# A change to a kernel

A Trainium2 kernel in raw Bass for eight cores. Each change is traced through the code before it is run; then its result is given, and at the end why.

## The inputs

From the reference program:

~~~python
kernel_name = 'mk_seq_preln_d1_jaxref_1024_bda8b1'
def setup_inputs(seed: int = 0):
    np.random.seed(seed)
    _w = jnp.asarray
    def _L0_attn_setup():
        import jax, jax.numpy as jnp
        import numpy as np
        N_HEADS = 1
        LATENT_DIM = 1024
        SCALE = 1.0 / float(np.sqrt(LATENT_DIM * N_HEADS))
        key = jax.random.key(seed)
        kx, kq, ko = jax.random.split(key, 3)
        B, S, D = (4, 4096, 1024)
        x = jax.random.normal(kx, (B, S, D), dtype=jnp.float32)
        w_qkv = jax.random.normal(kq, (3 * N_HEADS * (LATENT_DIM // N_HEADS), D), dtype=jnp.float32) * 0.02
        w_o = jax.random.normal(ko, (LATENT_DIM, N_HEADS * (LATENT_DIM // N_HEADS)), dtype=jnp.float32) * 0.02
        return {'x': x, 'w_qkv': w_qkv, 'w_o': w_o}
    _L0_attn_in = _L0_attn_setup()
    def _L0_ffn_setup():
        import jax, jax.numpy as jnp
        import numpy as np
        EPS = 1e-06
        LN_EPS = 1e-05
        def _absmean_core(W):
            gamma = jnp.mean(jnp.abs(W)) + EPS
            Ws = W / gamma
            Wq = jnp.sign(Ws) * jnp.minimum(jnp.round(jnp.abs(Ws)), 1.0)
            return (Wq, gamma)
        @jax.custom_vjp
        def absmean(W):
            return _absmean_core(W)[0]
        def _absmean_fwd(W):
            Wq, gamma = _absmean_core(W)
            return (Wq, gamma)
        def _absmean_bwd(gamma, g):
            return (g / gamma,)
        absmean.defvjp(_absmean_fwd, _absmean_bwd)
        def layernorm(x, w, b, eps=LN_EPS):
            mu = jnp.mean(x, axis=-1, keepdims=True)
            var = jnp.mean((x - mu) ** 2, axis=-1, keepdims=True)
            return (x - mu) * jax.lax.rsqrt(var + eps) * w + b
        key = jax.random.key(seed)
        k1, k2, k3 = jax.random.split(key, 3)
        d, h = (1024, 4096)
        B, T = (8, 2048)
        return {'x': jax.random.normal(k1, (B, T, d), jnp.float32), 'W_fc': jax.random.normal(k2, (h, d), jnp.float32), 'ln_w': jnp.ones((h,), jnp.float32), 'ln_b': jnp.zeros((h,), jnp.float32), 'W_proj': jax.random.normal(k3, (d, h), jnp.float32)}
    _L0_ffn_in = _L0_ffn_setup()
    _d = {
        "L0_attn_x": _L0_attn_in["x"],
        "L0_attn_w_qkv": _L0_attn_in["w_qkv"],
        "L0_attn_w_o": _L0_attn_in["w_o"],
        "L0_ffn_W_fc": _L0_ffn_in["W_fc"],
        "L0_ffn_ln_w": _L0_ffn_in["ln_w"],
        "L0_ffn_ln_b": _L0_ffn_in["ln_b"],
        "L0_ffn_W_proj": _L0_ffn_in["W_proj"],
    }
    _x0 = _d["L0_attn_x"]
    _d["L0_attn_x"] = jax.random.normal(jax.random.fold_in(jax.random.key(seed), 1), (16, 2048, 1024), dtype=_x0.dtype)
    del _x0
    return _d
~~~

## The kernel

This version passes the check below. Parts that the changes do not touch are left out, as marked.

~~~python
import numpy as np
import concourse.bass as bass
import concourse.mybir as mybir
from concourse.bass_utils import run_bass_kernel_spmd
from contextlib import ExitStack
F32 = mybir.dt.float32
I32 = mybir.dt.int32
BF16 = mybir.dt.bfloat16
F16 = mybir.dt.float16
F8 = mybir.dt.float8e4
AX = mybir.AxisListType.X
OP = mybir.AluOpType
AF = mybir.ActivationFunctionType
NCORES = 8
NT = 4096
D = 1024
H = 4096
NB = 8
NJ = 32
EPS = 1e-5
QEPS = 1e-6
INV_H = 1.0 / 4096.0
INV_W = 1.0 / float(D * H)
LSCALE = 1024.0
XO = list(range(4, 16)) + list(range(4))
SCAN0, SCAN1 = 1, 26
def scan_pairs(j):
    if not SCAN0 <= j < SCAN1:
        return []
    n = SCAN1 - SCAN0
    return list(range(16 * (j - SCAN0) // n, 16 * (j - SCAN0 + 1) // n))
J_GP = 27
J_QP = 29
N_QP0 = NJ - J_QP
LA = 4
K_V = (0, 8, 10, 12, 14)
K_ABS = 8
def build_nc():
    nc = bass.Bass("TRN2", target_bir_lowering=False)
    dx = nc.dram_tensor("x", [NT, D], F32, kind="ExternalInput").ap()
    dwv = nc.dram_tensor("wv", [D, D], F32, kind="ExternalInput").ap()
    dwo = nc.dram_tensor("wo", [D, D], F32, kind="ExternalInput").ap()
    dwf = nc.dram_tensor("wf", [16, 128, 2048], F32, kind="ExternalInput").ap()
    dwp = nc.dram_tensor("wp", [H, D], F32, kind="ExternalInput").ap()
    dlnw = nc.dram_tensor("lnw", [128, 32], F32, kind="ExternalInput").ap()
    dlnb = nc.dram_tensor("lnb", [128, 32], F32, kind="ExternalInput").ap()
    dident = nc.dram_tensor("ident", [128, 128], F32, kind="ExternalInput").ap()
    dout = nc.dram_tensor("out", [NT, D], F32, kind="ExternalOutput").ap()
    xg = dx.rearrange("(g p) d -> g p d", p=128)
    og = dout.rearrange("(g p) d -> g p d", p=128)
    wvg = dwv.rearrange("(c p) d -> c p d", p=128)
    wog = dwo.rearrange("(c p) d -> c p d", p=128)
    wpg = dwp.rearrange("(j p) d -> j p d", p=128)
    es = ExitStack()
    ps = lambda n, w: es.enter_context(nc.psum_tensor(n, [128, w], F32))
    sem = lambda n: es.enter_context(nc.semaphore(n))
    top = [(nc.sbuf_base + 31) // 32 * 32]
    def at(n, shape, dt, offset):
        return nc.alloc_sbuf_tensor_at(n, shape, dt, offset=offset)
    def new(n, shape, dt, nbytes):
        o = top[0]
        top[0] += (nbytes + 31) // 32 * 32
        return at(n, shape, dt, o)
    with es:
        big = top[0]
        top[0] += 131072
        WF = at("WF", [128, NJ, D], F32, big)
        WO1 = at("WO1", [128, 4, D], F32, big + 114688)
        G = at("G", [128, NJ, 2, 512], F16, big)
        QP = at("QP", [128, NJ, D], F8, big + 65536)
        hi32 = big + 98304
        U = at("U", [128, D], F32, hi32)
        AV = [at(f"AV{k}", [128, D], F32, hi32 + 4096 * (1 + k)) for k in range(2)]
        ATT1 = at("ATT1", [128, D], F32, hi32 + 12288)
        XE = [at(f"XE{k}", [128, D], F32, hi32 + 16384 + 4096 * k) for k in range(2)]
        HLm = [at(f"HL{k}", [128, 2, D], F16, hi32 + 24576 + 4096 * k) for k in range(2)]
        wv_at = top[0]
        QF = new("QF", [128, NJ, D], F8, 32768)
        WV = at("WV", [128, 8, D], F32, wv_at)
        lt_at = top[0]
        LT = new("LT", [128, 2, 8, 512], F16, 16384)
        WO0 = at("WO0", [128, 4, D], F32, lt_at)
        XRT = new("XR", [128, 4, D], F32, 16384)
        XR = [XRT[:, k, :] for k in range(4)]
        XR2 = [XRT[:, 2 * k:2 * k + 2, :].rearrange("p k d -> p (k d)") for k in range(2)]
        XS = [at(f"XS{n}", [128, D], F32, wv_at + 4096 * n) for n in range(8)]
        XS += [at(f"XS{8 + n}", [128, D], F32, lt_at + 4096 * n) for n in range(4)] + XR
        ATT0 = new("ATT0", [128, D], F32, 4096)
        s_at = top[0]
        S1 = new("S1", [128, 512], F32, 2048)
        S2 = new("S2", [128, 512], F32, 2048)
        gt_at = top[0]
        GT = [new(f"GT{k}", [128, 512], F32, 2048) for k in range(2)]
        i16_at = top[0]
        GSQ = new("GSQ", [128, 512], F32, 2048)
        split = at("split", [128, 32], F32, i16_at + 512)
        ident16 = at("ident16", [128, 128], F16, i16_at)
        HL0 = [at("HLa", [128, 2, D], F16, gt_at), at("HLb", [128, 2, D], F16, s_at)]
        HL = lambda gr: (HL0 if gr < 4 else HLm)[gr % 2]
        ATT = [ATT0, ATT1]
        lnw = new("lnw_c", [128, 32], F32, 128)
        lnb = new("lnb_c", [128, 32], F32, 128)
        LW = new("LW", [128, NJ, 6], BF16, 384)
        ident = new("ident_c", [128, 128], F32, 512)
        small = new("small", [128, 156], F32, 624)
        _c = [0]
        def cols(n):
            a = _c[0]
            _c[0] += n
            return small[:, a:a + n]
        one = cols(1); selu = cols(1); selv = cols(1)
        mx = cols(1); icc = cols(1); cc = cols(1)
        bnp = cols(24); mv1 = cols(8); mv2 = cols(8)
        ve = cols(4); rc1 = cols(4); r1 = cols(4); nb1 = cols(4)
        rc2 = cols(4); r2 = cols(4); nb2 = cols(4)
        vcol = cols(8); acol = cols(8); kcol = cols(1)
        pscan = cols(32)
        gsum = cols(1); tf = cols(1); tp = cols(1)
        m3 = cols(4); t3 = cols(4); rc3 = cols(4); r3 = cols(4); r3c = cols(4); nmr = cols(4)
        FB = ps("FB", 2048)
        PB = ps("PB", 2048)
        F = [FB[:, 512 * k:512 * k + 512] for k in range(4)]
        P = [PB[:, 1024 * k:1024 * k + 1024] for k in range(2)]
        d_cfg = sem("d_cfg")
        d_ring = [sem(f"d_ring{k}") for k in range(4)]
        d_x = [sem(f"d_x{k}") for k in range(12)]
        d_wv = [sem(f"d_wv{k}") for k in range(4)]
        d_wo = [sem(f"d_wo{k}") for k in range(4)]
        d_wf = [sem(f"d_wf{k}") for k in range(16)]
        d_tr = [sem(f"d_tr{k}") for k in range(2)]
        d_xe = [sem(f"d_xe{k}") for k in range(2)]
        d_out = [sem(f"d_out{k}") for k in range(2)]
        v_cfg = sem("v_cfg"); v_mx = sem("v_mx"); v_lw = sem("v_lw")
        v_rc1 = sem("v_rc1"); v_v = sem("v_v"); v_a = sem("v_a"); v_wa = sem("v_wa"); v_att = sem("v_att")
        v_rc2 = sem("v_rc2"); v_l = sem("v_l"); v_lo = sem("v_lo")
        v_gf = sem("v_gf"); v_tf = sem("v_tf"); v_qf = sem("v_qf")
        v_gp = sem("v_gp"); v_tp = sem("v_tp"); v_qp = sem("v_qp")
        v_hi = sem("v_hi"); v_s2 = sem("v_s2"); v_g = sem("v_g"); v_ev = sem("v_ev"); v_i16 = sem("v_i16")
        v_uv = sem("v_uv"); v_uvs = sem("v_uvs")
        v_rc3 = sem("v_rc3"); v_pf = sem("v_pf"); v_rest = sem("v_rest")
        v_rc4 = sem("v_rc4"); v_nb4 = sem("v_nb4"); v_acc = sem("v_acc")
        a_r1 = sem("a_r1"); a_r2 = sem("a_r2"); a_hi = sem("a_hi"); a_r3 = sem("a_r3")
        a_scf = sem("a_scf"); a_sf = sem("a_sf"); a_scp = sem("a_scp"); a_sp = sem("a_sp")
        a_gelu = sem("a_gelu"); a_sq = sem("a_sq")
        a_r4 = sem("a_r4"); a_l4 = sem("a_l4")
        a_ev = sem("a_ev")
        p_tr = sem("p_tr"); p_mx = sem("p_mx"); p_sv = sem("p_sv"); p_vb = sem("p_vb"); p_ab = sem("p_ab")
        p_gf = sem("p_gf"); p_gp = sem("p_gp"); p_fc = sem("p_fc"); p_proj = sem("p_proj")
        p_stat = sem("p_stat"); p_uv = sem("p_uv"); p_uvs = sem("p_uvs"); p_svb = sem("p_svb")
        ring = []
        for b in range(1, NB):
# ... lines 152 to 154 left out
            if b == 3:
                ring += [("wa", n) for n in range(16)]
        at_ring = {what: 68 + m for m, what in enumerate(ring)}
        def landed(r):
            return d_ring[r % 4], 16 * (r // 4 + 1)
        def released(m):
            what, n = ring[m]
            if what == "ln2":
                return v_lo, n + 1
            if what == "att":
                return v_acc, n + 1
            return v_wa, 16 + n + 1
        block = es.enter_context(nc.Block())
        @block.sync
        def _(sync):
            sync.dma_start(out=ident[:], in_=dident[:]).then_inc(d_cfg, 16)
            sync.dma_start(out=lnw[:], in_=dlnw[:]).then_inc(d_cfg, 16)
            sync.dma_start(out=lnb[:], in_=dlnb[:]).then_inc(d_cfg, 16)
            for n in range(16):
                if n < 12:
                    sync.dma_start(out=XS[n][:], in_=xg[XO[n], :, :]).then_inc(d_x[n], 16)
                else:
                    sync.dma_start(out=XS[n][:], in_=xg[XO[n], :, :]).then_inc(d_ring[n - 12], 16)
            for k in range(4):
# ... lines 179 to 181 left out
            for k in range(4):
                WO, h = (WO0, k) if k < 2 else (WO1, k - 2)
                if k < 2:
                    sync.wait_ge(p_sv, 2 * k + 10)
# ... lines 186 to 192 left out
            def transposes(gr):
                sync.wait_ge(v_lo, gr + 1)
                for s in range(2):
                    sync.dma_start_transpose(out=LT[:, s, :, 128 * (gr % 4):128 * (gr % 4) + 128],
                                             in_=HL(gr)[:, s, :]).then_inc(d_tr[gr % 2], 16)
            for t in range(32):
                if t < 4:
                    sync.wait_ge(v_lo, t + 1)
                else:
                    sync.wait_ge(a_scp, (t - 4) // 2 + 1)
                r = 4 + t
                sync.dma_start(out=XR[r % 4][:], in_=wpg[t, :, :]).then_inc(d_ring[r % 4], 16)
            for u in range(32):
                if u < 4:
                    sync.wait_ge(a_scp, 15 + u // 2)
                else:
                    sync.wait_ge(v_qp, u - 3)
# ... lines 210 to 259 left out
        def _(scalar):
            def sign_f(j, n=1):
                if j == 0:
                    scalar.wait_ge(v_tf, 1)
                scalar.activation(out=QF[:, j:j + n, :], in_=WF[:, j:j + n, :], func=AF.Sign, saturate=False,
                                  bias=tf).then_inc(a_sf, n)
            def sign_p(u):
                s, v = landed(36 + u)
                scalar.wait_ge(s, v)
                if u == 0:
                    scalar.wait_ge(v_tp, 1)
                scalar.activation(out=QP[:, u, :], in_=XR[(36 + u) % 4][:], func=AF.Sign, saturate=False,
                                  bias=tp).then_inc(a_sp, 1)
            def ln2(b):
                scalar.wait_ge(v_rc2, b + 1)
                scalar.activation(out=r2, in_=rc2, func=AF.Sqrt, scale=LSCALE * LSCALE).then_inc(a_r2, 1)
                for g in range(4):
                    gr = 4 * b + g
                    r = at_ring[("ln2", gr)]
                    scalar.wait_ge(v_l, gr + 1)
                    if gr >= 6:
                        scalar.wait_ge(d_tr[gr % 2], 32 * (gr // 2 - 2))
                    scalar.activation(out=HL(gr)[:, 0, :], in_=XR[r % 4][:], func=AF.Copy).then_inc(a_hi, 1)
            def stats(b):
                scalar.wait_ge(v_rc3, b + 1)
                scalar.activation(out=r3, in_=rc3, func=AF.Sqrt).then_inc(a_r3, 1)
            def abs_f(k):
                if k in K_V:
                    return
                n = k - sum(v < k for v in K_V)
                scalar.wait_ge(d_wf[k], 16)
                if n >= 1:
                    scalar.wait_ge(a_scf, n)
                if k < 15:
                    scalar.activation(out=PB[:].rearrange("p (j d) -> p j d", j=2), in_=WF[:, 2 * k:2 * k + 2, :],
                                      func=AF.Abs, accum_out=pscan[:, k:k + 1]).then_inc(a_scf, 1)
                else:
                    scalar.activation(out=P[0], in_=WF[:, 31, :], func=AF.Abs,
                                      accum_out=pscan[:, 16:17]).then_inc(a_scf, 1)
            def hi_0(g):
                scalar.wait_ge(v_l, g + 1)
                if g >= 2:
                    scalar.wait_ge(p_tr, 4 * (g - 2) + 4)
                scalar.activation(out=HL(g)[:, 0, :], in_=XR[g][:], func=AF.Copy).then_inc(a_hi, 1)
            def evict_hi(g):
                for h in range(2):
                    u = 4 * g + h
                    scalar.wait_ge(p_tr, u + 1)
                    scalar.activation(out=LT[:, 0, 4 * h:4 * h + 4, 128 * g:128 * g + 128],
                                      in_=F[u % 3].rearrange("p (c t) -> p c t", t=128),
                                      func=AF.Copy).then_inc(a_ev, 1)
            scalar.preload_act_table(AF.Sqrt)
            for q in range(8):
                k = 2 * (q % 2)
                scalar.wait_ge(v_rc1, q + 1)
                scalar.activation(out=r1[:, k:k + 2], in_=rc1[:, k:k + 2], func=AF.Sqrt).then_inc(a_r1, 1)
            for k in range(K_ABS):
                abs_f(k)
            scalar.wait_ge(v_rc2, 1)
            scalar.activation(out=r2, in_=rc2, func=AF.Sqrt, scale=LSCALE * LSCALE).then_inc(a_r2, 1)
            hi_0(0)
            hi_0(1)
            evict_hi(0)
            hi_0(2)
            evict_hi(1)
            hi_0(3)
            evict_hi(2)
            evict_hi(3)
            for k in range(K_ABS, 16):
                abs_f(k)
            scalar.preload_act_table(AF.Gelu)
            for j in range(LA):
                sign_f(j)
            for b in range(NB):
                for j in range(NJ):
                    c = NJ * b + j
                    if b == 0 and j % 2 == 0 and j + LA < NJ:
                        sign_f(j + LA, 2)
                    scalar.wait_ge(p_fc, c + 1)
                    if c >= 2:
                        scalar.wait_ge(v_g, c - 1)
                    scalar.activation(out=GT[c % 2][:], in_=F[j % 4], func=AF.Gelu,
                                      scale=1.0 / LSCALE).then_inc(a_gelu, 1)
                    if c >= 1:
                        scalar.wait_ge(v_s2, c)
                    scalar.wait_ge(a_gelu, c + 1)
                    scalar.activation(out=GSQ[:], in_=GT[c % 2][:], func=AF.Square).then_inc(a_sq, 1)
                    if b == 0:
                        for k in scan_pairs(j):
                            for t in (2 * k, 2 * k + 1):
                                s, v = landed(4 + t)
                                scalar.wait_ge(s, v)
                            if k >= 1:
                                scalar.wait_ge(a_scp, k)
                            scalar.activation(out=PB[:], in_=XR2[k % 2], func=AF.Abs,
                                              accum_out=pscan[:, k:k + 1]).then_inc(a_scp, 1)
                        if j >= J_QP:
                            if j == J_QP:
                                scalar.wait_ge(v_qf, 24)
                            sign_p(j - J_QP)
                if b == 0:
                    for u in range(N_QP0, NJ):
                        sign_p(u)
                scalar.preload_act_table(AF.Sqrt)
                if b == 0:
                    stats(0)
                    ln2(1)
                else:
                    if b + 1 < NB:
                        ln2(b + 1)
                    stats(b)
                if b == 1:
                    for q in range(4):
                        scalar.wait_ge(v_rc4, q + 1)
                        scalar.activation(out=r1, in_=rc1, func=AF.Sqrt).then_inc(a_r4, 1)
                        scalar.wait_ge(v_nb4, q + 1)
                        scalar.wait_ge(a_r4, q + 1)
                        for g in range(4):
                            r = at_ring[("att", 4 * q + g)]
                            scalar.activation(out=XR[r % 4][:], in_=XR[r % 4][:], func=AF.Identity,
                                              scale=r1[:, g:g + 1], bias=nb1[:, g:g + 1]).then_inc(a_l4, 1)
                if b + 1 < NB:
                    scalar.preload_act_table(AF.Gelu)
        @block.tensor
        def _(tensor):
            def spread(col, out, signal):
                last = None
                for c in range(8):
                    last = tensor.matmul(out=out[:, 128 * c:128 * c + 128],
                                         lhsT=col[:, c:c + 1].to_broadcast([128, 128]),
                                         rhs=ident[:], start=True, stop=True, skip_group_check=True)
                last.then_inc(signal, 1)
            def sums(b):
                last = None
                for q in range(4):
                    for k, S in enumerate((S1, S2)):
                        last = tensor.matmul(out=F[2][:, 2 * q + k:2 * q + k + 1],
                                             lhsT=S[:, 128 * q:128 * q + 128], rhs=one,
                                             start=True, stop=True, skip_group_check=True)
                last.then_inc(p_stat, 1)
            ones = one.to_broadcast([128, 128])
            tensor.wait_ge(d_cfg, 48)
            tensor.wait_ge(v_mx, 1)
# ... lines 403 to 420 left out
            for g in range(4):
                for sp in range(2):
                    for h in range(2):
                        u = 4 * g + 2 * sp + h
                        if h == 0 and sp == 0:
                            tensor.wait_ge(a_hi, g + 1)
                        if h == 0 and sp == 1:
                            tensor.wait_ge(v_lo, g + 1)
                        if u >= 3:
                            w = u - 3
                            if w // 2 % 2 == 0:
                                tensor.wait_ge(a_ev, 2 * (w // 4) + w % 2 + 1)
                            else:
                                tensor.wait_ge(v_ev, 2 * (w // 4) + w % 2 + 1)
                        last = None
                        for c in range(4):
                            d = 4 * h + c
# ... lines 438 to 441 left out
            tensor.wait_ge(v_gf, 1)
            tensor.matmul(out=F[3][:, 0:1], lhsT=ones, rhs=gsum, start=True, stop=True).then_inc(p_gf, 1)
            for b in range(NB):
                for j in range(NJ):
                    c = NJ * b + j
                    if j == 0:
                        if b == 0:
                            tensor.wait_ge(a_ev, 8)
                            tensor.wait_ge(v_ev, 8)
                        else:
                            for k in range(2):
                                tensor.wait_ge(d_tr[k], 64 * b)
                        if b == 1:
                            tensor.wait_ge(v_uvs, 1)
                            tensor.wait_ge(v_pf, 3)
                        if b == 3:
                            tensor.wait_ge(v_att, 2)
                    if j == 2 and b >= 1:
                        tensor.wait_ge(v_rc3, b)
                    if b == 0:
                        tensor.wait_ge(v_qf, j + 1)
                    if c >= 4:
                        tensor.wait_ge(a_gelu, c - 3)
                    last = None
                    for d in range(8):
                        for s in range(2):
                            last = tensor.matmul(out=F[j % 4], lhsT=QF[:, j, 128 * d:128 * d + 128],
                                                 rhs=LT[:, s, d, :],
                                                 start=(d == 0 and s == 0), stop=(d == 7 and s == 1))
                    last.then_inc(p_fc, 1)
                    if b == 0 and j == J_GP:
                        tensor.wait_ge(v_gp, 1)
                        tensor.matmul(out=PB[:, 2044:2045], lhsT=ones, rhs=gsum,
                                      start=True, stop=True).then_inc(p_gp, 1)
                if b == 0:
                    O = [P[0], P[1], FB[:, 0:1024]]
                    tensor.wait_ge(v_tp, 1)
                    for j in range(NJ):
                        tensor.wait_ge(v_g, j + 1)
                        tensor.wait_ge(v_qp, j + 1)
                        if j == 0:
                            tensor.wait_ge(a_gelu, NJ)
                        for tg in range(3):
                            last = None
                            for s in range(2):
                                for hh in range(2):
                                    last = tensor.matmul(out=O[tg][:, 512 * hh:512 * hh + 512],
                                                         lhsT=G[:, j, s, 128 * tg:128 * tg + 128],
                                                         rhs=QP[:, j, 512 * hh:512 * hh + 512],
                                                         start=(j == 0 and s == 0), stop=(j == 31 and s == 1),
                                                         skip_group_check=True)
                            if j == 31:
                                last.then_inc(p_proj, 1)
                        if j == 0:
                            tensor.wait_ge(v_s2, NJ)
                            sums(0)
                    tensor.wait_ge(v_rc3, 1)
                    last = None
                    for j in range(NJ):
                        for hh in range(2):
                            q = 32 * (j % 4)
                            last = tensor.matmul(out=F[2 + hh][q:q + 6, :], lhsT=LW[:, j, :],
                                                 rhs=QP[:, j, 512 * hh:512 * hh + 512],
                                                 start=(j < 4), stop=(j >= 28), skip_group_check=True,
                                                 tile_position=(0, q))
                    last.then_inc(p_uv, 1)
                    tensor.wait_ge(v_pf, 1)
                    for j in range(NJ):
                        last = None
                        for s in range(2):
                            for hh in range(2):
                                last = tensor.matmul(out=P[0][:, 512 * hh:512 * hh + 512],
                                                     lhsT=G[:, j, s, 384:512],
                                                     rhs=QP[:, j, 512 * hh:512 * hh + 512],
                                                     start=(j == 0 and s == 0), stop=(j == 31 and s == 1),
                                                     skip_group_check=True)
                        if j == 31:
                            last.then_inc(p_proj, 1)
                        if j in (3, 9):
                            k = 0 if j == 3 else 1
                            tensor.wait_ge(v_uv, k + 1)
                            sel = (selu, selv)[k]
                            last = None
                            for hh in range(2):
                                last = tensor.matmul(out=F[2 + hh], lhsT=sel.to_broadcast([128, 128]),
# ... lines 527 to 529 left out
                    continue
                for tg in range(4):
                    n = 4 * b + tg
                    tensor.wait_ge(v_pf, n if n == 4 else n - 1)
                    halves = [(0,), (1,)] if n == 31 else [(0, 1)]
                    for part in halves:
                        last = None
                        for j in range(NJ):
                            if tg == 0:
                                tensor.wait_ge(v_g, NJ * b + j + 1)
                            for s in range(2):
                                for hh in part:
                                    last = tensor.matmul(out=P[tg % 2][:, 512 * hh:512 * hh + 512],
                                                         lhsT=G[:, j, s, 128 * tg:128 * tg + 128],
                                                         rhs=QP[:, j, 512 * hh:512 * hh + 512],
                                                         start=(j == 0 and s == 0), stop=(j == 31 and s == 1),
                                                         skip_group_check=True)
                        last.then_inc(p_proj, 1)
                    if tg == 0:
                        tensor.wait_ge(a_gelu, NJ * (b + 1))
                        sums(b)
                        if b == 2:
                            tensor.wait_ge(v_acc, 16)
                            for hh in range(2):
                                last = tensor.matmul(out=F[hh], lhsT=ones, rhs=ATT1[:, 512 * hh:512 * hh + 512],
                                                     start=True, stop=True)
                            last.then_inc(p_svb, 1)
                    if b == 2 and tg == 1:
                        tensor.wait_ge(v_v, 2)
                        spread(vcol, FB[:, 0:1024], p_vb)
                    if b == 2 and tg == 2:
                        tensor.wait_ge(v_a, 2)
                        spread(acol, FB[:, 0:1024], p_ab)
        @block.vector
        def _(vector):
            def group_stats(tile, out):
                vector.bn_stats(out=bnp[:, 0:6], in_=tile[:, 0:512])
                vector.bn_stats(out=bnp[:, 6:12], in_=tile[:, 512:1024])
                vector.drain()
                vector.bn_aggr(out=out, in_=bnp[:, 0:12])
            def split3(src, dst):
                vector.tensor_copy(out=dst(0), in_=src)
                vector.drain()
                vector.tensor_tensor(out=split[:], in0=src, in1=dst(0), op=OP.subtract)
                vector.drain()
                vector.tensor_copy(out=dst(1), in_=split[:])
                vector.drain()
                vector.tensor_tensor(out=dst(2), in0=split[:], in1=dst(1), op=OP.subtract)
            def attend(tile, row, col, c):
                return vector.scalar_tensor_tensor(out=tile, in0=tile, scalar=1.0, in1=row,
                                                   op0=OP.mult, op1=OP.mult, accum_out=col[:, c:c + 1])
            def ln2_l(b):
# ... lines 582 to 598 left out
                for g in range(4):
                    gr = 4 * b + g
                    r = gr if b == 0 else at_ring[("ln2", gr)]
                    vector.tensor_scalar(out=XR[r % 4][:], in0=XR[r % 4][:], scalar1=r2[:, g:g + 1],
                                         scalar2=nb2[:, g:g + 1], op0=OP.mult, op1=OP.add).then_inc(v_l, 1)
            def ln2_lo(gr):
                r = gr if gr < 4 else at_ring[("ln2", gr)]
                vector.wait_ge(v_l, gr + 1)
                vector.wait_ge(a_hi, gr + 1)
                vector.tensor_tensor(out=HL(gr)[:, 1, :], in0=XR[r % 4][:], in1=HL(gr)[:, 0, :],
                                     op=OP.subtract).then_inc(v_lo, 1)
            def ln2(b):
                ln2_l(b)
                for g in range(4):
                    ln2_lo(4 * b + g)
            def evict_lo(g):
                for h in range(2):
                    u = 4 * g + 2 + h
                    vector.wait_ge(p_tr, u + 1)
                    vector.tensor_copy(out=LT[:, 1, 4 * h:4 * h + 4, 128 * g:128 * g + 128],
                                       in_=F[u % 3].rearrange("p (c t) -> p c t", t=128)).then_inc(v_ev, 1)
            def abs_f(k):
                vector.wait_ge(d_wf[k], 16)
                vector.tensor_reduce(out=pscan[:, k:k + 1], in_=WF[:, 2 * k:2 * k + 2, :].rearrange("p j d -> p (j d)"),
                                     axis=AX, op=OP.add, apply_absolute_value=True)
            def quant_f(j, n=1):
                vector.wait_ge(a_sf, j + n)
                vector.scalar_tensor_tensor(out=QF[:, j:j + n, :], in0=WF[:, j:j + n, :], scalar=tf,
                                            in1=QF[:, j:j + n, :], op0=OP.is_gt, op1=OP.min,
                                            saturate=False).then_inc(v_qf, n)
            def quant_p(u):
                vector.wait_ge(a_sp, u + 1)
                vector.scalar_tensor_tensor(out=QP[:, u, :], in0=XR[(36 + u) % 4][:], scalar=tp, in1=QP[:, u, :],
                                            op0=OP.is_gt, op1=OP.min, saturate=False).then_inc(v_qp, 1)
            def threshold(src, out):
                vector.tensor_scalar(out=out, in0=src, scalar1=INV_W, scalar2=QEPS, op0=OP.mult, op1=OP.add)
                vector.drain()
                return vector.tensor_scalar(out=out, in0=out, scalar1=0.5, scalar2=None, op0=OP.mult)
# ... lines 637 to 654 left out
            def first(gr, ps):
                xe = XE[gr % 2]
                vector.wait_ge(d_xe[gr % 2], 16 * (gr // 2 + 1))
                vector.wait_ge(p_proj, gr + 1)
                vector.scalar_tensor_tensor(out=xe[:], in0=ps, scalar=r3c[:, gr:gr + 1], in1=xe[:],
                                            op0=OP.mult, op1=OP.add).then_inc(v_pf, 1)
            def rest(gr):
                xe = XE[gr % 2]
                vector.drain()
                vector.scalar_tensor_tensor(out=xe[:], in0=U[:], scalar=nmr[:, gr:gr + 1], in1=xe[:],
                                            op0=OP.mult, op1=OP.add)
                vector.drain()
                vector.tensor_tensor(out=xe[:], in0=xe[:], in1=AV[0][:], op=OP.add).then_inc(v_rest, 1)
            def epilogue(gr):
                tg, b = gr % 4, gr // 4
# ... lines 670 to 677 left out
                if gr < 31:
                    vector.wait_ge(p_proj, gr + 1)
                    vector.scalar_tensor_tensor(out=xe[:], in0=ps, scalar=r3c[:, tg:tg + 1], in1=xe[:],
                                                op0=OP.mult, op1=OP.add).then_inc(v_pf, 1)
                else:
                    for hh in range(2):
                        c = slice(512 * hh, 512 * hh + 512)
                        vector.wait_ge(p_proj, 32 + hh)
                        vector.scalar_tensor_tensor(out=xe[:, c], in0=ps[:, c], scalar=r3c[:, tg:tg + 1],
                                                    in1=xe[:, c], op0=OP.mult, op1=OP.add).then_inc(v_pf, 1)
            def second_batch(q):
                for g in range(4):
# ... lines 690 to 701 left out
                for g in range(4):
# ... lines 703 to 707 left out
                    else:
                        vector.drain()
                        vector.tensor_tensor(out=ATT1[:], in0=ATT1[:], in1=tile[:], op=OP.add).then_inc(v_acc, 1)
            vector.memset(one, 1.0)
            vector.wait_ge(d_cfg, 48)
# ... lines 713 to 722 left out
            vector.drain()
            vector.tensor_scalar(out=icc.bitcast(I32), in0=icc.bitcast(I32), scalar1=0x7F800000, scalar2=None,
                                 op0=OP.bitwise_and)
            vector.drain()
            vector.reciprocal(out=cc, in_=icc)
            vector.drain()
            vector.tensor_scalar(out=cc, in0=cc, scalar1=16.0, scalar2=None, op0=OP.mult)
            vector.tensor_scalar(out=icc, in0=icc, scalar1=0.0625, scalar2=None, op0=OP.mult)
            vector.drain()
            vector.tensor_scalar(out=lnw[:], in0=lnw[:], scalar1=cc, scalar2=None, op0=OP.mult)
            vector.drain()
            split3(lnw[:], lambda s: LW[:, :, s])
            vector.drain()
            split3(lnb[:], lambda s: LW[:, :, 3 + s])
            vector.drain()
            for q in range(8):
                m = 2 * (q % 2)
                for i in range(2):
                    n = 2 * q + i
                    if n < 12:
                        vector.wait_ge(d_x[n], 16)
                    else:
                        vector.wait_ge(d_ring[n - 12], 16)
                    vector.bn_stats(out=bnp[:, 12 * i:12 * i + 6], in_=XS[n][:, 0:512])
# ... lines 747 to 753 left out
                var = mv1[:, 2 * m:2 * m + 4].rearrange("p (g k) -> p g k", k=2)[:, :, 1]
                vector.tensor_scalar(out=ve[:, m:m + 2], in0=var, scalar1=EPS, scalar2=None, op0=OP.add)
                vector.drain()
                vector.reciprocal(out=rc1[:, m:m + 2], in_=ve[:, m:m + 2]).then_inc(v_rc1, 1)
            vector.wait_ge(p_sv, 16)
            vector.tensor_copy(out=kcol, in_=F[2][:, 0:1])
            vector.drain()
            vector.tensor_scalar(out=ATT0[:], in0=FB[:, 0:1024], scalar1=kcol, scalar2=None, op0=OP.subtract)
            vector.drain()
            for c in range(8):
# ... lines 764 to 767 left out
            for c in range(8):
                vector.wait_ge(d_wo[c // 2], 16)
                attend((WO0 if c < 4 else WO1)[:, c % 4, :], FB[:, 0:1024], acol, c).then_inc(v_wa, 1)
            vector.drain().then_inc(v_a, 1)
            abs_f(0)
            vector.wait_ge(p_ab, 1)
            vector.tensor_copy(out=ATT0[:], in_=FB[:, 0:1024]).then_inc(v_att, 1)
            vector.drain()
            ln2_l(0)
            ln2_lo(0)
            ln2_lo(1)
            evict_lo(0)
            ln2_lo(2)
            evict_lo(1)
            ln2_lo(3)
            evict_lo(2)
            evict_lo(3)
            for k in K_V[1:]:
                abs_f(k)
            vector.wait_ge(d_wf[15], 16)
            vector.tensor_reduce(out=pscan[:, 15:16], in_=WF[:, 30, :], axis=AX, op=OP.add, apply_absolute_value=True)
            vector.wait_ge(a_scf, 16 - len(K_V))
            vector.drain()
            vector.reduce_sum(out=gsum, in_=pscan[:, 0:17], axis=AX).then_inc(v_gf, 1)
            vector.wait_ge(p_gf, 1)
            threshold(F[3][:, 0:1], tf).then_inc(v_tf, 1)
            for j in range(LA):
                quant_f(j)
            for b in range(NB):
                for j in range(NJ):
                    c = NJ * b + j
                    vector.wait_ge(a_gelu, c + 1)
                    g = GT[c % 2]
                    vector.tensor_scalar(out=G[:, j, 0, :], in0=g[:], scalar1=lnw[:, j:j + 1], scalar2=None,
                                         op0=OP.mult).then_inc(v_hi, 1)
                    if b == 0 and j % 2 == 0 and j + LA < NJ:
                        quant_f(j + LA, 2)
                    vector.wait_ge(a_sq, c + 1)
                    if j == 0:
                        if b >= 1:
                            vector.wait_ge(p_stat, b)
                        vector.tensor_copy(out=S1[:], in_=g[:])
                        vector.tensor_copy(out=S2[:], in_=GSQ[:]).then_inc(v_s2, 1)
                    else:
                        vector.tensor_tensor(out=S1[:], in0=S1[:], in1=g[:], op=OP.add)
                        vector.tensor_tensor(out=S2[:], in0=S2[:], in1=GSQ[:], op=OP.add).then_inc(v_s2, 1)
                    vector.wait_ge(v_hi, c + 1)
                    vector.scalar_tensor_tensor(out=G[:, j, 1, :], in0=g[:], scalar=lnw[:, j:j + 1],
                                                in1=G[:, j, 0, :], op0=OP.mult, op1=OP.subtract).then_inc(v_g, 1)
                    if b == 0:
                        if j == SCAN1 - 1:
                            vector.wait_ge(a_scp, 16)
                            vector.reduce_sum(out=gsum, in_=pscan[:, 0:16], axis=AX).then_inc(v_gp, 1)
                        if j == J_GP:
                            vector.wait_ge(p_gp, 1)
                            threshold(PB[:, 2044:2045], tp).then_inc(v_tp, 1)
                        if j >= J_QP:
                            quant_p(j - J_QP)
                if b == 0:
                    for u in range(N_QP0, NJ):
                        quant_p(u)
                    stats(0)
                    ln2(1)
                    first(0, P[0])
                    first(1, P[1])
                    vector.wait_ge(p_uv, 1)
                    vector.tensor_copy(out=AV[1][:], in_=FB[:, 1024:2048]).then_inc(v_uv, 1)
                    vector.wait_ge(p_uvs, 1)
                    vector.tensor_copy(out=U[:], in_=FB[:, 1024:2048]).then_inc(v_uv, 1)
                    vector.wait_ge(p_uvs, 2)
                    vector.tensor_copy(out=AV[1][:], in_=FB[:, 1024:2048]).then_inc(v_uvs, 1)
                    vector.drain()
                    vector.tensor_tensor(out=AV[0][:], in0=AV[1][:], in1=ATT0[:], op=OP.add)
                    rest(0)
                    rest(1)
                    first(2, FB[:, 0:1024])
                    rest(2)
                    epilogue(3)
                    continue
                if b + 1 < NB:
                    ln2(b + 1)
                stats(b)
                epilogue(4 * b)
# ... lines 851 to 874 left out
                if b == 2:
                    vector.wait_ge(p_ab, 2)
                    vector.tensor_copy(out=ATT1[:], in_=FB[:, 0:1024]).then_inc(v_att, 1)
                    vector.drain()
                    vector.tensor_tensor(out=AV[1][:], in0=AV[1][:], in1=ATT1[:], op=OP.add)
                    vector.drain()
                epilogue(4 * b + 3)
    return nc
_NC_CACHE = None
def kernel(L0_attn_x, L0_attn_w_qkv, L0_attn_w_o, L0_ffn_W_fc, L0_ffn_ln_w,
# ... lines 885 to 891 left out
    wp = np.ascontiguousarray(np.asarray(L0_ffn_W_proj, dtype=np.float32).T)
    lnw = np.ascontiguousarray(np.asarray(L0_ffn_ln_w, dtype=np.float32).reshape(32, 128).T)
    lnb = np.ascontiguousarray(np.asarray(L0_ffn_ln_b, dtype=np.float32).reshape(32, 128).T)
    ident = np.eye(128, dtype=np.float32)
    if _NC_CACHE is None:
        _NC_CACHE = build_nc()
# ... lines 898 to 909 left out
~~~

## The check

Each version is built for the chip and then run in the instruction-level simulator with its race detector on. The run must end, and the outputs must be finite and agree with the reference within bounds. A version can fail by a data race, a semaphore race, a deadlock, NaN or inf, wrong values, a read of memory that it has not written, or a refusal by the build. The simulator fills memory that was never written with NaN and refuses most reads of bytes that still belong to an earlier tile. The race detector takes semaphore waits and drains, with what follows from them, as order. Queue order serves between TensorE's matmuls and transposes, except in the row-tile case below; on another engine it does not order a compute instruction's write after an earlier compute instruction's read, whatever the distance. It also counts as data races, when nothing orders them, two engines on one PSUM bank and 32-partition quadrant, reads included; two matmuls from different row tiles of one tiling mode into one bank and quadrant; and two Pool instructions in which different Q7 cores both read or both write the same 16 partitions, the cores being counted from each operand's start partition. A wait on an engine's compute instruction covers its earlier compute instructions. Most reads of SBUF or PSUM bytes last written under another tensor's name are refused, padding included.

## Change 1, to the kernel above

~~~diff
--- before.py
+++ after.py
@@ -23,14 +23,9 @@
 INV_W = 1.0 / float(D * H)
 LSCALE = 1024.0
 XO = list(range(4, 16)) + list(range(4))
-SCAN0, SCAN1 = 1, 26
-def scan_pairs(j):
-    if not SCAN0 <= j < SCAN1:
-        return []
-    n = SCAN1 - SCAN0
-    return list(range(16 * (j - SCAN0) // n, 16 * (j - SCAN0 + 1) // n))
-J_GP = 27
-J_QP = 29
+SCAN_AT = (1, 3, 5, 7, 9, 11, 12, 13, 15, 17, 19, 20, 21, 23, 25, 27)
+J_GP = 28
+J_QP = 30
 N_QP0 = NJ - J_QP
 LA = 4
 K_V = (0, 8, 10, 12, 14)
@@ -90,9 +85,9 @@
         S1 = new("S1", [128, 512], F32, 2048)
         S2 = new("S2", [128, 512], F32, 2048)
         gt_at = top[0]
-        GT = [new(f"GT{k}", [128, 512], F32, 2048) for k in range(2)]
-        i16_at = top[0]
-        GSQ = new("GSQ", [128, 512], F32, 2048)
+        GTQ = new("GTQ", [128, 3, 512], F32, 6144)
+        GT = lambda c: GTQ[:, c % 3 if c < NJ else c % 2, :]
+        i16_at = gt_at + 4096
         split = at("split", [128, 32], F32, i16_at + 512)
         ident16 = at("ident16", [128, 128], F16, i16_at)
         HL0 = [at("HLa", [128, 2, D], F16, gt_at), at("HLb", [128, 2, D], F16, s_at)]
@@ -121,6 +116,7 @@
         PB = ps("PB", 2048)
         F = [FB[:, 512 * k:512 * k + 512] for k in range(4)]
         P = [PB[:, 1024 * k:1024 * k + 1024] for k in range(2)]
+        GSQ = lambda c: PB[:, 512 * (c % 3):512 * (c % 3) + 512] if c < NJ else GTQ[:, 2, :]
         d_cfg = sem("d_cfg")
         d_ring = [sem(f"d_ring{k}") for k in range(4)]
         d_x = [sem(f"d_x{k}") for k in range(12)]
@@ -336,22 +332,24 @@
                     if b == 0 and j % 2 == 0 and j + LA < NJ:
                         sign_f(j + LA, 2)
                     scalar.wait_ge(p_fc, c + 1)
-                    if c >= 2:
+                    if b == 0 and c >= 3:
+                        scalar.wait_ge(v_g, c - 2)
+                    elif b >= 1:
                         scalar.wait_ge(v_g, c - 1)
-                    scalar.activation(out=GT[c % 2][:], in_=F[j % 4], func=AF.Gelu,
+                    scalar.activation(out=GT(c), in_=F[j % 4], func=AF.Gelu,
                                       scale=1.0 / LSCALE).then_inc(a_gelu, 1)
-                    if c >= 1:
+                    if b == 0 and c >= 3:
+                        scalar.wait_ge(v_s2, c - 2)
+                    elif b >= 1:
                         scalar.wait_ge(v_s2, c)
                     scalar.wait_ge(a_gelu, c + 1)
-                    scalar.activation(out=GSQ[:], in_=GT[c % 2][:], func=AF.Square).then_inc(a_sq, 1)
+                    scalar.activation(out=GSQ(c), in_=GT(c), func=AF.Square).then_inc(a_sq, 1)
                     if b == 0:
-                        for k in scan_pairs(j):
+                        for k in (i for i, at_j in enumerate(SCAN_AT) if at_j == j):
                             for t in (2 * k, 2 * k + 1):
                                 s, v = landed(4 + t)
                                 scalar.wait_ge(s, v)
-                            if k >= 1:
-                                scalar.wait_ge(a_scp, k)
-                            scalar.activation(out=PB[:], in_=XR2[k % 2], func=AF.Abs,
+                            scalar.activation(out=XR2[k % 2], in_=XR2[k % 2], func=AF.Abs,
                                               accum_out=pscan[:, k:k + 1]).then_inc(a_scp, 1)
                         if j >= J_QP:
                             if j == J_QP:
@@ -797,25 +795,27 @@
                 for j in range(NJ):
                     c = NJ * b + j
                     vector.wait_ge(a_gelu, c + 1)
-                    g = GT[c % 2]
-                    vector.tensor_scalar(out=G[:, j, 0, :], in0=g[:], scalar1=lnw[:, j:j + 1], scalar2=None,
+                    g = GT(c)
+                    vector.tensor_scalar(out=G[:, j, 0, :], in0=g, scalar1=lnw[:, j:j + 1], scalar2=None,
                                          op0=OP.mult).then_inc(v_hi, 1)
                     if b == 0 and j % 2 == 0 and j + LA < NJ:
                         quant_f(j + LA, 2)
                     vector.wait_ge(a_sq, c + 1)
+                    if j >= 1:
+                        vector.wait_ge(v_s2, c)
                     if j == 0:
                         if b >= 1:
                             vector.wait_ge(p_stat, b)
-                        vector.tensor_copy(out=S1[:], in_=g[:])
-                        vector.tensor_copy(out=S2[:], in_=GSQ[:]).then_inc(v_s2, 1)
+                        vector.tensor_copy(out=S1[:], in_=g)
+                        vector.tensor_copy(out=S2[:], in_=GSQ(c)).then_inc(v_s2, 1)
                     else:
-                        vector.tensor_tensor(out=S1[:], in0=S1[:], in1=g[:], op=OP.add)
-                        vector.tensor_tensor(out=S2[:], in0=S2[:], in1=GSQ[:], op=OP.add).then_inc(v_s2, 1)
+                        vector.tensor_tensor(out=S1[:], in0=S1[:], in1=g, op=OP.add)
+                        vector.tensor_tensor(out=S2[:], in0=S2[:], in1=GSQ(c), op=OP.add).then_inc(v_s2, 1)
                     vector.wait_ge(v_hi, c + 1)
-                    vector.scalar_tensor_tensor(out=G[:, j, 1, :], in0=g[:], scalar=lnw[:, j:j + 1],
+                    vector.scalar_tensor_tensor(out=G[:, j, 1, :], in0=g, scalar=lnw[:, j:j + 1],
                                                 in1=G[:, j, 0, :], op0=OP.mult, op1=OP.subtract).then_inc(v_g, 1)
                     if b == 0:
-                        if j == SCAN1 - 1:
+                        if j == SCAN_AT[-1]:
                             vector.wait_ge(a_scp, 16)
                             vector.reduce_sum(out=gsum, in_=pscan[:, 0:16], axis=AX).then_inc(v_gp, 1)
                         if j == J_GP:
~~~

### Trace

1. The hunks in order.
 - Constants: `SCAN_AT` with 16 entries replaces `scan_pairs`. `J_GP` goes 27 to 28 and `J_QP` 29 to 30, so `N_QP0` becomes 2.
 - SBUF: `GTQ` [128, 3, 512] replaces two `GT` tiles and `GSQ`. `i16_at = gt_at + 4096`.
 - PSUM: `GSQ(c)` is a bank of `PB` for c < 32 and `GTQ[:, 2, :]` afterwards.
 - ScalarE loop: depth three in block 0 on `v_g` and `v_s2`; the scan writes `XR2` in place and no longer waits on `a_scp`.
 - VectorE loop: the new names, an added `v_s2` wait for j >= 1, and the final reduce at j = 27.

2. Space and aliases. `GTQ` is 3 * 512 * 4 = 6144 bytes, the same as 2048 * 3 before, so the total does not grow. `i16_at` is still the old GSQ address, and `HLa` still covers the first 4096 bytes. Does `GT(2)` overwrite `ident16` too early? Its first write is at c = 2, after `p_fc`. TensorE reached that only past `a_ev` 8 and `v_ev` 8, which follow every transpose read of `ident16`. `HLa` reads by those transposes and by `ln2_lo` precede the same point. `split` is long finished. Every `GTQ` slot is written under that name before it is read.

3. GT depth in block 0. Gelu(c) writes slot c % 3, last used by c-3. The line is `scalar.wait_ge(v_g, c - 2)`, meaning indices 0..c-3 are done. At c = 3 it waits for 1, at c = 16 for 14, at c = 31 for 29. Is the earlier Square(c-3) read, on the same ScalarE, ordered too? VectorE waited for `a_sq` >= c-2 before that `v_g` increment, so it is.

4. The switch at c = 32. GT(32) is slot 0, last held by c = 30; `v_g` >= 31 covers indices 0..30. GSQ(32) is slot 2, last held by GT(29); the wait `v_s2` >= 32 covers it, and `v_g` >= 31 covers the final G read of 29. GT(33) is slot 1, last held by 31; `v_g` >= 32 covers it. From there slots 0 and 1 alternate and GSQ follows the old single-buffer rule.

5. GSQ within block 0, between ScalarE and VectorE. Square(c) writes PB bank c % 3. `v_s2` >= c-2 says the S2 add of c-3 is done, so the bank is free. VectorE reads after `a_sq` >= c+1. The neighbouring Squares use other banks, so these two engines do not meet on one. The operand forms are legal: fp32 writes to PSUM from ScalarE, and a `tensor_tensor` with only one PSUM input, S2 being in SBUF.

6. First use of PB for GSQ. Earlier `abs_f` writes from ScalarE covered PB. VectorE waited `a_scf` for 11 before `v_gf`, then raised `v_tf`, on which `sign_f(0)` waited before c = 0. That closes write after write.

7. Scan. At j = 1 k = 0 runs; at j = 12 and 13 k = 6 and 7; at j = 27 k = 15, a total of 16 increments. `XR2[k % 2]` is written in place after both landings; the next load waits `a_scp` (t-4)//2+1, which now covers a write as well as a read. Without `a_scp` waits, pscan columns differ and XR halves alternate, and a reused half is ordered through the DMA landing. VectorE at j = 27 waits `a_scp` 16; ScalarE reaches that scan after Square(27), needing only `v_s2` 25. No cycle arises.

8. The threshold product. TensorE at j = 28 waits `v_gp` 1 and writes column 2044, which is PB bank 3 (1536..2047). GSQ uses only banks 0 to 2, and VectorE reads after `p_gp`. `sign_p(0)` at j = 30 waits `v_tp`, raised at VectorE's j = 28. This is ordered.

9. The other user of PB banks 0 to 2 is the block 0 projection: `O = [P[0], P[1], FB[:, 0:1024]]`. P[0] is PB banks 0 and 1. Which waits precede its first matmul? They are `v_tp` 1, `v_g` 1, `v_qp` 1 and, at j = 0, `a_gelu` 32. `sums(0)`'s `tensor.wait_ge(v_s2, NJ)` stands after the whole j = 0 group.

10. What do these cover? `v_qp` 1 is `quant_p(0)`, issued by VectorE at j = 30 after index 30's S2 add, so all squares and reads through 30 are ordered. `a_gelu` 32 is Gelu(31). Square(31) is a later ScalarE instruction: it does `scalar.wait_ge(a_gelu, c + 1)` with c + 1 = 32, the same value that releases TensorE. It writes `PB[:, 512 * (31 % 3) ...]`, and 31 % 3 = 1, so columns 512..1023, bank 1.

11. Does anything order that against TensorE? The first projection group, tg = 0, s = 0, hh = 1, writes `O[0][:, 512:1024]`, the same bank and all four quadrants. None of the four waits reaches `a_sq` 32 or `v_s2` 32. VectorE's read of GSQ(31) into S2 is equally unordered, since `v_s2` 32 is waited for only after the j = 0 matmuls. Before the change PB's last non-TensorE use lay ahead of `v_tp`, so the placement of that wait did no harm. The Trainium skill's PSUM page says the hardware neither arbitrates nor stalls such a meeting: two engines on one bank and quadrant raise a collision and lose data. Even without an exact overlap in time, Square(31) could overwrite the projection's partial sum, or VectorE could read it as a square.

12. Can TensorE be held back by accident? Its previous work is the j = 31 fc group, which Gelu(31) itself needed, and printed lines show no other wait between. The hidden lines of `stats` run on VectorE later than this point and cannot order TensorE here. The absence of an ordering edge is therefore fixed by the program.

13. Forecast. Slot rotation, the block boundary, the in-place scan and bank 3 all close. One fault remains: in block 0 the projection into bank 1 of PB is released by `a_gelu` 32 alone while Square(31) and its VectorE reader still use that bank. The missing edge exists on every schedule, and no refusal or hang appears ahead of it. A data race is expected as the first failure.

Verdict before the run: it fails with a data race (chance of passing: 4 in 100).

### Result

The version failed with a data race.

~~~text
PsumBankConflict: PSUM bank conflict (core 0): PE WRITE(PB) and the earlier Activation WRITE(PB) both use PSUM bank 5, partitions 0-31, and nothing orders them: the earlier instruction is Activation instruction #131 and engine PE is only synchronized with Activation instructions through #130.
Prior Instruction I-947 : ACT Activation out=[dt.float32@PB_set+512:[[2048, 128], [1, 512]]] in=[dt.float32@GTQ_75_set+512:[[1536, 128], [1, 512]], 0, 1, 0] func=ActivationFunctionType.Square  update:S[a_sq]++1
Current Instruction I-3262 :  PE Matmult out=[dt.float32@PB_set+512:[[2048, 128], [1, 512]]] in=[dt.float8e4@QP_46_set+512:[[32768, 128], [1, 512]], dt.float16@G_45_set:[[32768, 128], [1, 128]]] start_tensor_calc=True stop_tensor_calc=False tile_size=(128, 128) tile_position=(0, 0) 
~~~

## Trying a fix

Step 11 already found this. Activation instruction #131, the prior write at PB_set+512, is Square(31); PE's order reaches only #130, Gelu(31), through a_gelu 32. Bank 5 is PB's bank 1. The v_s2 32 wait must precede the first projection group, covering Square(31) and VectorE's read together.

~~~diff
--- before.py
+++ after.py
@@ -480,4 +480,5 @@
                         if j == 0:
                             tensor.wait_ge(a_gelu, NJ)
+                            tensor.wait_ge(v_s2, NJ)
                         for tg in range(3):
                             last = None
@@ -492,5 +493,4 @@
                                 last.then_inc(p_proj, 1)
                         if j == 0:
-                            tensor.wait_ge(v_s2, NJ)
                             sums(0)
                     tensor.wait_ge(v_rc3, 1)
~~~

VectorE raises v_s2 to 32 after waiting for a_sq 32 and reading GSQ(31), so all squares and their reads precede the projection. Index 31 needs only p_fc 32 and earlier work, so no cycle arises, and sums(0) keeps its order. The banks of indices 29 and 30 are covered too. The three-slot rotation and in-place scan recount cleanly. The remaining risk lies in left-out lines. Chance of passing: 91 in 100.

The patched version passed the check.

The run confirms that `v_s2` 32 ahead of the j = 0 group closes the race and adds no deadlock; the patched version was not run on a chip. The patch cures the fault and keeps the whole change. It also holds back the first matmul of the j = 0 group, which writes `PB`'s bank 0 and did not need this wait; the second one writes bank 1 and did. No other printed place needs mending.

## Why change 1 failed

The rule is the bank rule of the Trainium skill's PSUM page, which the checker enforces: two engines that touch one bank and quadrant need an order between them. In the kernel before the change `GSQ` lay in SBUF, and the scans' writes to `PB` preceded `v_tp`, for which TensorE already waited.

A chip is exposed too: that page says such accesses, when they coincide, are not stalled, raise an error and lose data.

The trace in hindsight. Steps 10 and 11 decided it, and the message confirms the pair of engines and the matmul.

One phrase is false. Step 7 says ScalarE reaches the j = 27 scan "needing only `v_s2` 25". It also needs `p_fc` 28, `v_g` 25, `a_gelu` 28 and the two ring landings. The conclusion stands: `p_fc` 28 needs `v_qf` 28, which VectorE supplies at j = 22, before its `a_scp` 16 wait at j = 27.

Step 11's second race, VectorE's read of GSQ(31), is not in the message; the patched version closes it with the same wait. That version keeps the three-slot GT, the three rotating banks for the squares and the in-place scan, so those doubts are settled for the simulator.

To carry over. When a scratch buffer moves into PSUM banks that a later matmul group takes over, check that the group's waits cover the scratch's last write and last read, not merely the instruction issued just before that write.
